# A change to a kernel

A Trainium2 kernel in Tile. Each change is traced through the code before it is run; then its result is given, and at the end why.

## The inputs

The reference program's inputs, by name, type and shape:

~~~text
L0_attn_x: float32 [2, 1024, 128]
L0_attn_ln_scale: float32 [128]
L0_attn_ln_bias: float32 [128]
L0_attn_wq: float32 [128, 128]
L0_attn_wk: float32 [128, 128]
L0_attn_wv: float32 [128, 128]
L0_ffn_gate_W: float32 [128, 8]
L0_ffn_W1: float32 [8, 128, 64]
L0_ffn_b1: float32 [8, 64]
L0_ffn_W2: float32 [8, 64, 128]
L0_ffn_b2: float32 [8, 128]
L0_ffn_Ws1: float32 [128, 64]
L0_ffn_bs1: float32 [64]
L0_ffn_Ws2: float32 [64, 128]
L0_ffn_bs2: float32 [128]
L0_ffn_route_scale: float32 []
L1_attn_Wq: float32 [128, 1024]
L1_attn_Wk: float32 [128, 512]
L1_attn_Wv: float32 [128, 512]
L1_attn_Wo: float32 [1024, 128]
L1_ffn_scale: float32 [128]
L1_ffn_gate_w: float32 [16, 128]
L1_ffn_gate_b: float32 [16]
L1_ffn_mlp1_w: float32 [16, 256, 128]
L1_ffn_mlp1_b: float32 [16, 256]
L1_ffn_mlp2_w: float32 [16, 128, 128]
L1_ffn_mlp2_b: float32 [16, 128]
~~~

## The kernel

This version passes the check below. Parts that the changes do not touch are left out, as marked.

~~~python
import math
from collections import Counter, defaultdict
from itertools import islice
from contextlib import ExitStack
import concourse.bass as bass
import concourse.tile as tile
from concourse import mybir
from concourse.masks import make_identity
F32 = mybir.dt.float32
F32R = mybir.dt.float32r
I32 = mybir.dt.int32
AF = mybir.ActivationFunctionType
ALU = mybir.AluOpType
AX = mybir.AxisListType
PE = mybir.EngineType.PE
PSUM = bass.MemoryType.PSUM
DRAM = bass.MemoryType.DRAM
D = 128
B = 2
T = 1024
NCHUNK = 4
CH = 512
TPC = 4
ORDER = """
# ... lines 25 to 28 left out
APART = (3, 4, 6, 7, 12, 14, 15, 18, 21, 22, 24, 26, 27, 28, 29, 30, 31)
INV_SQRT_D = 1.0 / float(D) ** 0.5
def cols(t, w=128):
    return slice(t * w, (t + 1) * w)
def run(*gens):
    for g in gens:
        for _ in g:
            pass
class Side:
    def __init__(self, net=None):
        self.q = []
        self.net = net
    def add(self, gen):
        self.q.append(gen)
    def step(self, n=1):
        while n > 0 and self.q:
            with ExitStack() as ctx:
                if self.net is not None:
                    for ins in self.net.marks.values():
                        ctx.enter_context(self.net.tc.issue_after(ins.ins))
                if next(self.q[0], self) is self:
                    self.q.pop(0)
                else:
                    n -= 1
    def drain(self):
        while self.q:
            self.step()
class Net:
    def __init__(self, tc, aps):
        self.tc = tc
        self.nc = tc.nc
        self.a = aps
    def pool(self, ctx, name, bufs=1, space=None, side=None):
        kw = {} if space is None else {"space": space}
        if space is not DRAM:
            kw["reuse_waits"] = "tile"
        if side is not None:
            kw["side"] = side
        return ctx.enter_context(self.tc.tile_pool(name=name, bufs=bufs, **kw))
    def setup(self, ctx):
# ... lines 69 to 71 left out
        self.nx = Counter()
        self.psu = None
        self.early = True
        self.const = self.pool(ctx, "const")
        self.small = self.pool(ctx, "small", 4)
# ... lines 77 to 80 left out
        self.psy = self.pool(ctx, "psy", 1, PSUM)
        self.x = [self.const.tile([128, TPC, D], F32, name=f"x_{c}") for c in range(NCHUNK)]
# ... lines 83 to 86 left out
        self.ident = self.const.tile([128, 128], F32, name="ident")
        make_identity(nc, self.ident)
        ones = self.tok.tile([128, CH], F32, tag="xT", name="ones")
        nc.vector.memset(ones, 1.0)
        self.ones_r = self.const.tile([128, 128], F32R, name="ones_r")
        nc.vector.tensor_copy(self.ones_r, ones[:, 0:128])
        self.ones = ones
    def pt(self, shape, name):
        return self.pst.tile(shape, F32, tag="t", name=name)
    def rsqrt(self, v, n, name):
        nc = self.nc
        y = self.small.tile([128, n], F32, tag="rsy", name=f"rs_{name}")
        w = self.small.tile([128, n], F32, tag="rsw", name=f"rw_{name}")
        nc.vector.tensor_single_scalar(w.bitcast(I32), v.bitcast(I32), 1, ALU.logical_shift_right)
        nc.vector.tensor_scalar(y.bitcast(I32), w.bitcast(I32), -1.0, float(0x5F3759DF), ALU.mult, ALU.add)
        for _ in range(3):
            nc.vector.tensor_mul(w, y, y)
            nc.vector.scalar_tensor_tensor(w, w, -0.5, v, ALU.mult, ALU.mult)
            nc.vector.scalar_tensor_tensor(y, w, 1.5, y, ALU.add, ALU.mult)
        return y
    def stats(self, srcs, name):
        nc = self.nc
        n = len(srcs)
        st = self.small.tile([128, n, nc.vector.BN_STATS_DIM], F32, tag="bnst", name=f"bs_{name}")
        mv = self.small.tile([128, n, 2], F32, tag="bnmv", name=f"mv_{name}")
        for i, src in enumerate(srcs):
            nc.vector.bn_stats(st[:, i, :], src)
            nc.vector.bn_aggr(mv[:, i, :], st[:, i, :])
            if i % 2 == 1:
                yield
        return mv
    def layer_norm(self, dsts, srcs, name, mul=1.0, eps=1e-5):
# ... lines 119 to 121 left out
        v = self.small.tile([128, n], F32, tag="rsv", name=f"rv_{name}")
# ... lines 123 to 125 left out
        for i in range(n):
# ... lines 127 to 129 left out
            if i % 2 == 1:
                yield
    def split(self, dst, src, lo=None):
        nc = self.nc
        nc.scalar.copy(dst[0], src)
        (lo or nc.vector).tensor_sub(dst[1], src, dst[0].bitcast(F32))
    def mm3(self, out, lhs, rhs, start=True, stop=True):
        for i, (l, r) in enumerate(((0, 0), (0, 1), (1, 0))):
            self.nc.tensor.matmul(out, lhsT=lhs[l], rhs=rhs[r], start=start and i == 0, stop=stop and i == 2)
    def transposes(self, dst, src):
        for t in range(TPC):
            self.nc.tensor.transpose(dst[:, cols(t)], src[:, t, :], self.ident)
    def attn0(self, ctx, cb, side_plan):
        nc, a = self.nc, self.a
        NG = 4
        wp = self.pool(ctx, "a0w")
        self.hot_r = wp.tile([128, CH], F32R, name="hot_r")
        nc.vector.tensor_copy(self.hot_r, self.ones)
        big = [self.pool(cb, "a0b0", side="right"), self.pool(ctx, "a0b1")]
        wk = self.pool(ctx, "a0wk", 2)
        ptp = self.pool(ctx, "a0pt", 8)
        ps_s = self.ps_s = self.pool(ctx, "a0s", 2, PSUM)
        def weight(name):
            return [wp.tile([128, 128], F32, name=name)] + [
                wp.tile([128, 128], F32R, name=f"{name}{i}") for i in range(2)
            ]
        wq, wk_, wq0, wk0 = (weight(x) for x in ("wq", "wk", "wq0s", "wk0s"))
        wv = wp.tile([128, 128], F32, name="wv")
        lnT = wp.tile([128, 2], F32, name="lnT")
        hm = wp.tile([128, 5], F32, name="hmask")
        mexp = [wp.tile([128, TPC, 128], F32R, name=f"mexp{i}") for i in range(2)]
        id_r = [wp.tile([128, 128], F32R, name=f"id_r{i}") for i in range(2)]
        lnsb = wp.tile([128, 2, D], F32, name="lnsb")
# ... lines 163 to 173 left out
        KS = [big[b].tile([128, NG, T], F32R, name=f"KS_{b}") for b in range(B)]
        V = [[big[b].tile([128, 4, 16, 32], F32, name=f"V_{b}_{i}") for i in range(2)] for b in range(B)]
        scratch = {}
        for k, c in [(0, 0), (1, 0), (1, 1), (0, 1), (1, 2), (1, 3), (0, 2), (0, 3)]:
            scratch[c, k] = self.dram.tile([NG, 4, 32, CH], F32, tag="a0d", name=f"{'qk'[k]}d_{c}", bufs=8)
        for c, k in list(scratch)[:3]:
            nc.sync.dma_start(out=scratch[c, k][:, :, 24:32, :], in_=self.hot_r.bitcast(F32))
        for x in mexp:
            nc.gpsimd.tensor_scalar_mul(x, self.ones.rearrange("p (t r) -> p t r", t=TPC), 0.0)
        nc.gpsimd.tensor_copy(id_r[0], self.ident)
        nc.gpsimd.tensor_scalar_mul(id_r[1], self.ident, hm[:, 4:5])
        self.load_x(2)
        self.load_x(3)
# ... lines 187 to 194 left out
        def prep_ln(cs, act=()):
# ... lines 196 to 198 left out
            v = self.small.tile([128, n], F32, tag="rsv", name=f"rv_a0_{cs[0]}")
            nc.vector.tensor_scalar(v, mv[:, :, 1], 1.000001, 1e-11, ALU.mult, ALU.add)
            rs = self.rsqrt(v, n, f"a0_{cs[0]}")
            if act:
                nm = self.small.tile([128, n], F32, tag="rsn", name=f"rn_a0_{cs[0]}")
                nc.vector.scalar_tensor_tensor(nm, mv[:, :, 0], -1.0, rs, ALU.mult, ALU.mult)
            yield
            for i, c in enumerate(cs):
                xn = xns[c] = self.tok.tile([128, TPC, D], F32, tag="xn", name=f"xn0_{c}")
                for t in range(TPC):
                    k = i * TPC + t
                    if c in act:
                        nc.scalar.activation(
                            xn[:, t, :], src[k], AF.Identity, bias=nm[:, k : k + 1], scale=rs[:, k : k + 1]
                        )
                    else:
                        nc.vector.tensor_scalar(
                            xn[:, t, :], src[k], mv[:, k, 0:1], rs[:, k : k + 1], ALU.subtract, ALU.mult
# ... lines 217 to 219 left out
        def prep_x0(c):
            tp = self.pt([128, CH], f"tp0_{c}")
            self.transposes(tp, xns[c])
            xT = self.tok.tile([128, CH], F32, tag="xT", name=f"xT0_{c}")
            xh = [self.hl.tile([128, CH], F32R, tag=f"fh{k}", name=f"xT{k}_{c}", bufs=3) for k in range(2)]
            nc.scalar.activation(xh[0], tp, AF.Identity, bias=lnT[:, 1:2], scale=lnT[:, 0:1])
            nc.vector.tensor_scalar(xT, tp, lnT[:, 0:1], lnT[:, 1:2], ALU.mult, ALU.add)
            nc.vector.tensor_sub(xh[1], xT, xh[0].bitcast(F32))
            xTs[c] = (xT, xh)
            yield
        def prep_x(c, dve=False):
            tp = self.pt([128, CH], f"tp0_{c}")
            self.transposes(tp, xns[c])
            xT = self.tok.tile([128, CH], F32, tag="xT", name=f"xT0_{c}")
            if dve:
                nc.vector.tensor_scalar(xT, tp, lnT[:, 0:1], lnT[:, 1:2], ALU.mult, ALU.add)
            else:
                nc.scalar.activation(xT, tp, AF.Identity, bias=lnT[:, 1:2], scale=lnT[:, 0:1])
            yield
            xh = [self.hl.tile([128, CH], F32R, tag=f"fh{k}", name=f"xT{k}_{c}", bufs=3) for k in range(2)]
# ... lines 240 to 242 left out
        def prep_q(c):
            p = self.pt([128, CH], f"pq_{c}")
            self.mm3(p, wq[1:], xTs[c][1])
            hl = [wk.tile([128, CH], F32R, tag=f"hl{k}", name=f"q{k}_{c}") for k in range(2)]
            self.split(hl, p)
            store(hl, (0, 0, 1), c, 0)
            if c < 2:
                qload(c)
            yield
        def qload(c):
            if c > 0:
                QM[c] = wk.tile([128, NG, CH], F32R, tag="QM", name=f"QM_{c}")
            bands(QM[c], scratch[c, 0], 0 if c else 1)
        def banded(dst, w, c, k):
            p = self.pt([128, CH], f"pb{k}_{c}")
            self.mm3(p, w[1:], xTs[c][1])
            t = wk.tile([128, CH], F32R, tag="bt", name=f"bt{k}_{c}")
            nc.scalar.activation(t, p, AF.Identity, bias=hm[:, 2 * k + 1 : 2 * k + 2], scale=hm[:, 2 * k : 2 * k + 1])
            nc.vector.tensor_sub(dst, p, t.bitcast(F32))
        def store(hl, order, c, k):
            d = scratch[c, k]
            for i, w in enumerate(order):
                nc.sync.dma_start(out=d[:, :, 8 * i : 8 * i + 8, :], in_=hl[w].bitcast(F32))
            return d
        def bands(dst, d, g0):
            nc.sync.dma_start(out=dst[:, g0:].bitcast(F32), in_=d[g0:].rearrange("g j r t -> (j r) g t"))
        def prep_k(c):
            p = self.pt([128, CH], f"pk_{c}")
            self.mm3(p, wk_[1:], xTs[c][1])
            hl = [wk.tile([128, CH], F32R, tag=f"hl{k}", name=f"k{k}_{c}") for k in range(2)]
            self.split(hl, p)
            bands(KS[c // 2][:, :, cols(c % 2, CH)], store(hl, (0, 1, 0), c, 1), 1 if c < 2 else 0)
            yield
        def prep_v(c):
            xT = xTs[c][0]
            p = self.pt([128, CH], f"pv_{c}")
            for t in range(TPC):
                nc.tensor.matmul(p[:, cols(t)], lhsT=xT[:, cols(t)], rhs=wv, start=True, stop=True)
            (nc.scalar.copy if c < 2 else nc.vector.tensor_copy)(
                V[c // 2][c % 2][:, :, :, 0:8], p.rearrange("p (t h d) -> p t h d", t=4, h=16)
            )
            yield
        def prep_res(c):
            xn = xns[c]
            nc.gpsimd.tensor_mul(xn, xn, lnsb[:, 0:1, :].to_broadcast([128, TPC, D]))
            nc.gpsimd.tensor_add(xn, xn, lnsb[:, 1:2, :].to_broadcast([128, TPC, D]))
            nc.gpsimd.tensor_add(self.x[c], self.x[c], xn)
            yield
        def prep(cs):
            yield from prep_ln(cs)
            for c in cs:
                yield from prep_x(c)
            for c in cs:
                yield from prep_k(c)
            for c in cs:
                yield from prep_q(c)
            for c in cs:
                yield from prep_v(c)
                yield from prep_res(c)
        QM = {}
        mxs = {}
        sts = []
        QX = {}
        def s_unit(n, t, h, pr):
            c, g = groups[n]
            if n not in mxs:
                mxs[n] = self.small.tile([128, 2, 4, TPC], F32, tag="mx", name=f"mx_{n}", bufs=3)
            ps = ps_s.tile([128, 2, CH], F32, tag="s", name=f"s_{n}_{t}_{h}_{pr}")
            for k in range(2):
                r = slice(32 * (2 * pr + k), 32 * (2 * pr + k) + 24)
                with ExitStack() as ctx:
                    if len(sts) > 5:
                        ctx.enter_context(self.tc.issue_after(sts[-5].ins))
                    self.last_s = nc.tensor.matmul(
                        ps[:, k, :], lhsT=QM[c][r, g, cols(t)], rhs=KS[c // 2][r, g, cols(h, CH)], start=True, stop=True
                    )
                if k == 0:
                    yield
            self.marks["V"] = nc.vector.tensor_reduce(
                mxs[n][:, h, 2 * pr : 2 * pr + 2, t : t + 1], ps, AX.X, ALU.max, negate=True
            )
        def dense(ps, k):
            for _ in range(k):
                nc.tensor.matmul(ps, lhsT=self.ones_r, rhs=self.hot_r, start=True, stop=True)
        def s_finish(n):
            m = mxs.pop(n)
            x = mexp[n % 2]
            nc.vector.tensor_tensor(
                x.rearrange("p t (j r) -> p j t r", j=4)[:, :, :, 24], m[:, 0], m[:, 1], ALU.min
            )
            def row():
                c, g = groups[n]
                ps = self.pt([128, CH], f"qx_{n}")
                nc.tensor.matmul(ps, lhsT=id_r[1], rhs=QM[c][:, g, :], start=True, stop=False)
                for t in range(TPC):
                    nc.tensor.matmul(ps[:, cols(t)], lhsT=x[:, t, :], rhs=id_r[0], start=False, stop=t == 3)
                QX[n] = wk.tile([128, CH], F32R, tag="QX", name=f"QX_{n}", bufs=3)
                nc.scalar.copy(QX[n], ps)
            due[now[0] + 4].append(row)
        pairs = [None, None]
        sts.clear()
        def st_unit(n, kt, j, wide=False):
            c, g = groups[n]
            if j % 2 == 0:
                pairs[0] = ptp.tile([128, 2, CH], F32, tag="pt", name=f"pt_{n}_{kt}_{j}")
                pairs[1] = ps_s.tile([128, 2, CH], F32, tag="s", name=f"stw_{n}_{kt}_{j}") if wide else None
            e = pairs[0][:, j % 2, :]
            w = pairs[1]
            ps = self.pt([128, CH], f"st_{n}_{kt}_{j}") if w is None else w[:, j % 2, :]
            sts.append(
                nc.tensor.matmul(
                    ps, lhsT=KS[c // 2][32 * j : 32 * j + 25, g, cols(kt)], rhs=QX[n][32 * j : 32 * j + 25, :],
                    start=True, stop=True,
                )
            )
            if w is None:
                self.marks["A"] = nc.scalar.activation(e, ps, AF.Exp, scale=INV_SQRT_D)
            elif j % 2 == 1:
                self.marks["A"] = nc.scalar.activation(pairs[0], w, AF.Exp, scale=INV_SQRT_D)
            return e
        avs = {}
        def av_half(n, kt, i, es):
            c, g = groups[n]
            if (kt, i) == (0, 0):
                avs[n] = self.psy.tile([128, CH], F32, tag="y", name=f"av_{n}")
            q = cols(i, 256)
            def av(j):
                return nc.tensor.matmul(
                    avs[n][cols(j, 32), q], lhsT=V[c // 2][kt // 4][:, kt % 4, 4 * g + j, :], rhs=es[j][:, q],
                    start=kt == 0 and i == 0, stop=kt == 7 and i == 1, tile_position=(0, 32 * j),
                )
            if (kt, i) == (0, 0):
                dense(avs[n], BURST)
            first = av(3)
            with self.tc.issue_after(first.ins):
                for j in (2, 1, 0):
                    av(j)
        def av_finish(n):
            o = wk.tile([128, CH], F32, tag="avs", name=f"avs_{n}", bufs=1)
            nc.scalar.copy(o, avs.pop(n))
            due[now[0] + 5].append(lambda: av_add(n, o))
        def av_add(n, o):
            c, g = groups[n]
            tp = self.pt([128, CH], f"avt_{n}")
            for t in range(TPC):
                nc.tensor.transpose(tp[:, cols(t)], o[:, cols(t)], self.ident)
            tv = tp.rearrange("p (t h e) -> p t h e", t=4, h=4)
            rz = self.small.tile([128, TPC, 4], F32, tag="rz", name=f"rz_{n}")
            nc.vector.reciprocal(rz, tv[:, :, :, 8])
            ov = self.small.tile([128, TPC, 4, 8], F32, tag="ov", name=f"ov_{n}", bufs=2)
            for t in range(TPC):
                nc.vector.tensor_mul(
                    ov[:, t], tv[:, t, :, 0:8], rz[:, t, :].unsqueeze(2).to_broadcast([128, 4, 8])
                )
            self.nx[("a0", c)] += 1
            xs = self.x[c][:, :, cols(g, 32)]
            nc.gpsimd.tensor_add(xs, xs, ov.rearrange("p t h e -> p t (h e)"))
        groups = [(c, g) for c in range(NCHUNK) for g in range(NG)]
        s_stream = [(n, t, h, pr) for n in range(16) for t in range(TPC) for h in range(2) for pr in range(2)]
        t_stream = [(n, kt, j) for n in range(16) for kt in range(8) for j in range(4)]
        LEAD = 19
        W0 = 22
        BURST = 5
        NW = 6
        AVLAG = 4
        hot = self.psy.tile([128, CH], F32, tag="y", name="hot")
        for _ in range(W0):
            nc.tensor.matmul(hot, lhsT=self.ones_r, rhs=self.hot_r, start=True, stop=True)
        run(prep_ln((0, 1), act=(1,)))
        run(prep_x(0), prep_x(1, True))
        QM[0] = wk.tile([128, NG, CH], F32R, tag="QM", name="QM_0")
        banded(QM[0][:, 0, :], wq0, 0, 0)
        for c in range(2):
            banded(KS[0][:, 0, cols(c, CH)], wk0, c, 1)
        side = Side(self)
        for g in (prep_k(0), prep_k(1), prep_q(0), prep_v(0), prep_v(1)):
            side.add(g)
        def warm(k):
            with self.tc.issue_after(self.last_s.ins):
                dense(hot, k)
        def s_gen():
            for n, t, h, pr in s_stream:
                yield from s_unit(n, t, h, pr)
                if (t, h, pr) == (3, 1, 1):
                    s_finish(n)
                yield
        sg = s_gen()
        now = [0]
        due = defaultdict(list)
        def tick():
            for f in due.pop(now[0], ()):
                f()
            now[0] += 1
        at = defaultdict(list)
        for n in range(16):
            for i in range(16):
                at[32 * n + 3 + AVLAG + (2 * i + 2 if i < 8 else 2 * i)].append((n, i // 2, i % 2))
        with self.tc.manual_schedule(engines={PE}):
            for u in range(2 * LEAD):
                next(sg)
                if u % 4 == 3 or u == 1:
                    warm(3 if side.q else NW)
                    side.step()
                tick()
            side.drain()
            for g in (prep_q(1), prep_res(0), prep_res(1)):
                side.add(g)
            es = {}
            over = False
            plan = {16: lambda: prep((2, 3))}
            plan.update(side_plan)
            u = 0
            while at or due:
                if over and u % 4 == 0:
                    dense(self.pt([128, CH], f"hot_{u}"), 1)
                if u in (136, 264):
                    qload(u // 128 + 1)
                if u in plan:
                    side.add(plan[u]())
                if u % (4 if u < 160 else 10 if u < 300 else 6) == 2:
                    if side.q:
                        side.step()
                        if not over and (u >= 160 or 16 < u < 54):
                            dense(self.pt([128, CH], f"hot_{u}"), 2)
                if u == 160:
                    assert not side.q
                if u < 9 and u % 2 == 0:
                    warm(2)
                if u < len(t_stream):
                    es[t_stream[u]] = st_unit(*t_stream[u], over)
                over = next(sg, True) is True
                if over and u % 4 == 1:
                    at[u + 2] = at.pop(u, []) + at.pop(u + 2, [])
                for n, kt, i in at.pop(u, ()):
                    av_half(n, kt, i, [es[n, kt, j] for j in range(4)])
                    if (kt, i) == (7, 1):
                        due[now[0] + 1].append(lambda n=n: av_finish(n))
                        if n == 7:
                            cb.close()
                tick()
                u += 1
            side.drain()
    def topk(self, sc, k, E, name):
        nc = self.nc
        n = sc.shape[1]
        idx = self.idx[:, 0:E].unsqueeze(1).to_broadcast([128, n, E])
        s1 = self.small.tile([128, n, 1], F32, tag="tk1", name=f"tk1_{name}")
        eq = self.small.tile([128, n, E], F32, tag="tk2", name=f"tk2_{name}")
        work = self.small.tile([128, n, E], F32, tag="tk3", name=f"tk3_{name}")
        sel = self.small.tile([128, n, E], F32, tag="tk4", name=f"tk4_{name}")
        first = self.small.tile([128, n, 1], F32, tag="tk5", name=f"tk5_{name}")
        for i in range(k):
            cur = sc if i == 0 else work
            m = first if i == 0 else s1
            nc.vector.tensor_reduce(m, cur, AX.X, ALU.max)
            nc.vector.tensor_tensor(eq, cur, m.to_broadcast([128, n, E]), ALU.is_equal)
# ... lines 499 to 503 left out
            if i == 0:
                nc.vector.tensor_copy(sel, eq)
            else:
                nc.vector.tensor_add(sel, sel, eq)
            yield
        return sel, first
    def normalise(self, w, E, name):
        nc = self.nc
        n = w.shape[1]
        s = self.small.tile([128, n, 1], F32, tag="nrm", name=f"nrm_{name}")
        nc.vector.tensor_reduce(s, w[:, :, 0:E], AX.X, ALU.add)
        nc.vector.reciprocal(s, s)
        nc.vector.tensor_mul(w[:, :, 0:E], w[:, :, 0:E], s.to_broadcast([128, n, E]))
    def ffn0_weights(self):
# ... lines 518 to 520 left out
        self.f0gw = wp.tile([128, 8], F32, name="f0gw")
        self.f0w1 = [wp.tile([128, 576], F32, name="f0w1")] + [wp.tile([128, 576], F32R, name=f"f0w1{i}") for i in range(2)]
        self.f0b1 = wp.tile([128, 5], F32, name="f0b1")
        self.f0w2 = wp.tile([128, 5, 128], F32, name="f0w2")
        self.f0b2 = wp.tile([9, 128], F32, name="f0b2")
        self.f0rs = wp.tile([128, 1], F32, name="f0rs")
        self.idx = self.const.tile([128, 16], F32, name="idx")
# ... lines 528 to 536 left out
    def ffn0_front(self, c):
        nc = self.nc
        E = 8
        assert self.nx[("a0", c)] == 4
        xl = self.tok.tile([128, TPC, D], F32, tag="xn", name=f"f0xl_{c}")
# ... lines 542 to 544 left out
        def pt(shape, name):
            if self.psu is not None:
                return self.psu.tile(shape, F32, tag="v", name=name, bufs=1)
            return self.pt(shape, name)
        tp = pt([128, CH], f"f0tp_{c}")
        self.transposes(tp, xl)
        xT = self.tok.tile([128, CH], F32, tag="xT", name=f"f0T_{c}")
        nc.scalar.copy(xT, tp)
        yield
        xh = [self.hl.tile([128, CH], F32R, tag=f"fh{k}", name=f"f0x{k}_{c}", bufs=3) for k in range(2)]
# ... lines 555 to 557 left out
        for t in range(TPC):
            nc.tensor.matmul(lg[:, t, :], lhsT=xT[:, cols(t)], rhs=self.f0gw, start=True, stop=True)
        sc = self.small.tile([128, TPC, E], F32, tag="f0sc", name=f"f0sc_{c}")
        nc.scalar.activation(sc, lg, AF.Exp, scale=-1.0)
        nc.vector.tensor_scalar(sc, sc, 1.0, None, ALU.add)
        nc.vector.reciprocal(sc, sc)
        nc.vector.tensor_scalar(sc, sc, self.f0rs, None, ALU.mult)
        yield
        sel, _ = yield from self.topk(sc, 2, E, f"f0_{c}")
        g = self.small.tile([128, TPC, E + 1], F32, tag="f0g", name=f"f0g_{c}")
# ... lines 568 to 573 left out
        gT = self.hl.tile([E + 1, CH], F32, tag="fgT", name=f"f0gT_{c}", bufs=3)
        nc.scalar.copy(gT, gp)
        gd = self.dram.tile([E, CH], F32, tag="f0gd", name=f"f0gd_{c}", bufs=4)
        nc.sync.dma_start(out=gd, in_=gT[0:E])
        self.f0st[c] = (xh, gT, gd)
        yield
    def ffn0_up(self, c):
        nc, wk = self.nc, self.f0k
        xh, gT, gd = self.f0st[c]
        gb = [wk.tile([128, CH], F32, tag="f0gb", name=f"f0gb_{c}_{f}", bufs=4) for f in range(4)]
        for e in range(8):
            nc.sync.dma_start(
                out=gb[e // 2][cols(e % 2, 64), :], in_=gd[e : e + 1, :].to_broadcast([64, CH])
            )
        hs = []
        for f in (4, 0, 1, 2, 3):
            m = 128 if f < 4 else 64
            if self.psu is None:
                p = self.pt([128, CH], f"f0p_{c}_{f}")
            else:
                p = self.psu.tile([128, CH], F32, tag="u", name=f"f0p_{c}_{f}", bufs=3)
            self.mm3(p[:m], [w[:, 128 * f : 128 * f + m] for w in self.f0w1[1:]], xh)
            h = wk.tile([128, CH], F32, tag="f0h", name=f"f0h_{c}_{f}", bufs=8)
            nc.scalar.activation(h[:m], p[:m], AF.Gelu, bias=self.f0b1[:m, f : f + 1])
            if f < 4:
                (nc.gpsimd if f in (0, 2) else nc.vector).tensor_mul(h, h, gb[f])
            hs.append((h, m, f))
            if self.early:
                yield
        self.f0st[c] = (gT, hs)
        yield
    def ffn0_down(self, c):
        nc = self.nc
        gT, hs = self.f0st.pop(c)
        whole = self.early
        if whole:
            y = self.psy.tile([128, TPC, D], F32, tag="y", name=f"f0y_{c}")
        for t in range(TPC):
            yt = y[:, t, :] if whole else self.pt([128, D], f"f0y_{c}_{t}")
            nc.tensor.matmul(yt, lhsT=gT[:, cols(t)], rhs=self.f0b2, start=True, stop=False)
            for h, m, f in hs:
                nc.tensor.matmul(yt, lhsT=h[:m, cols(t)], rhs=self.f0w2[:m, f, :], start=False, stop=(f == 3))
            if not whole:
                xt = self.x[c][:, t, :]
# ... lines 618 to 624 left out
    def attn1_weights(self, ctx):
# ... lines 626 to 628 left out
        self.cos = wp.tile([128, T], F32, name="cos")
        self.sin = wp.tile([128, T], F32, name="sin")
        self.cmask = wp.tile([128, 128], F32, name="cmask")
        self.bmask = wp.tile([4, 4, 1], F32, name="bmask")
        self.a1wq = [wp.tile([128, 1024], F32R, name=f"a1wq{i}") for i in range(2)]
        self.a1wk = [wp.tile([128, 512], F32R, name=f"a1wk{i}") for i in range(2)]
        self.a1wvo = [wp.tile([128, 4, 256], F32R, name=f"a1wvo{i}") for i in range(2)]
        for ws, nm, i in ((self.a1wk, "a1wk", 0), (self.a1wq, "a1wq", 0), (self.a1wq, "a1wq", 1)):
            raw = self.tok.tile([128, CH], F32, tag="xT", name=f"r_{nm}{i}")
            ld(out=raw, in_=a[nm][:, cols(i, CH)])
            yield
            self.split([w[:, cols(i, CH)] for w in ws], raw, nc.gpsimd)
            yield
        for kv in range(4):
            raw = self.tok.tile([128, CH], F32, tag="xT", name=f"r_wvo{kv}")
# ... lines 644 to 646 left out
            p = self.pt([128, 256], f"wvo_{kv}")
            nc.tensor.matmul(p, lhsT=raw[:, 0:128], rhs=raw[:, 128:384], start=True, stop=True)
            self.split([w[:, kv, :] for w in self.a1wvo], p)
            yield
# ... lines 651 to 655 left out
    def attn1_pools(self, ctx):
        self.a1x = self.pool(ctx, "a1x", 1, side="right")
        self.a1p = self.pool(ctx, "a1p", 2, side="right")
        self.a1r = self.pool(ctx, "a1r", 2, side="right")
        self.a1k = self.pool(ctx, "a1wkp", 2, side="right")
    def attn1_x(self, b):
        return [self.a1x.tile([128, 2, CH], F32R, tag=f"a1xT{k}", name=f"a1xT{k}_{b}") for k in range(2)]
    def attn1_front(self, b, xh, i):
# ... lines 664 to 666 left out
        xl = self.tok.tile([128, TPC, D], F32, tag="xn", name=f"a1xl_{c}")
# ... lines 668 to 675 left out
    def rope(self, dst, p, i, name):
        nc, wk = self.nc, self.a1r
        cs = cols(i, CH)
        A = wk.tile([128, CH], F32, tag="rA", name=f"rA_{name}", bufs=2)
        Bt = wk.tile([128, CH], F32, tag="rB", name=f"rB_{name}")
        nc.vector.tensor_mul(A, p, self.cos[:, cs])
        nc.vector.tensor_mul(Bt[0:64], p[64:128], self.sin[64:128, cs])
        nc.vector.tensor_mul(Bt[64:128], p[0:64], self.sin[0:64, cs])
        nc.gpsimd.tensor_add(A, A, Bt)
        nc.scalar.copy(dst[0], A)
        nc.gpsimd.tensor_sub(dst[1], A, dst[0].bitcast(F32))
    def attn1_proj(self, b, kv, xh):
        nc, pp = self.nc, self.a1p
        K = [pp.tile([128, T], F32R, tag=f"K{k}", name=f"K{k}_{b}_{kv}") for k in range(2)]
        Q = [pp.tile([128, 2, T], F32R, tag=f"Q{k}", name=f"Q{k}_{b}_{kv}") for k in range(2)]
        V = pp.tile([128, 8, 2, 129], F32, tag="V", name=f"V_{b}_{kv}")
        def gen():
            nc.gpsimd.memset(V[:, :, :, 128:129], 1.0)
            for i in range(2):
                assert (b, i) in self.fronts
                xi = [w[:, i, :] for w in xh]
                p = self.pt([128, CH], f"kp_{b}_{kv}_{i}")
                self.mm3(p, [w[:, cols(kv)] for w in self.a1wk], xi)
                self.rope([w[:, cols(i, CH)] for w in K], p, i, f"k_{b}_{kv}_{i}")
                yield
                for h in range(2):
                    hh = 2 * kv + h
                    p = self.pt([128, CH], f"qp_{b}_{hh}_{i}")
                    self.mm3(p, [w[:, cols(hh)] for w in self.a1wq], xi)
                    self.rope([w[:, h, cols(i, CH)] for w in Q], p, i, f"q_{b}_{hh}_{i}")
                    yield
                for j in range(2):
                    p = self.pt([128, 2, 256], f"vp_{b}_{kv}_{i}_{j}")
                    for u in range(2):
                        self.mm3(
                            p[:, u, :], [w[:, i, cols(2 * j + u)] for w in xh], [w[:, kv, :] for w in self.a1wvo]
                        )
                    k0 = 4 * i + 2 * j
                    nc.scalar.copy(V[:, k0 : k0 + 2, :, 0:128], p.rearrange("p u (h d) -> p u h d", h=2))
                    yield
        return (K, Q, V), gen()
    def rows_apart(self, b, kv, qc):
        return 16 * b + 4 * kv + qc in APART
    def attn1_s(self, kvt, b, kv, qc, res):
        nc, wk = self.nc, self.a1k
        K, Q, V = kvt
        m = self.small.tile([128, 4], F32, tag="a1m", name=f"m_{b}_{kv}_{qc}")
        for t in range(2):
            qt = 2 * qc + t
            n = (qt + 1) * 128
            for h in range(2):
                col = m[:, 2 * h + t : 2 * h + t + 1]
                ini = -3.0e38
                for k0 in range(0, n, CH):
                    k1 = min(n, k0 + CH)
                    s = self.a1s.tile([128, CH], F32, tag="s", name=f"s_{b}_{kv}_{h}_{qt}_{k0}")
                    with ExitStack() as ctx:
                        if len(self.sts1) > 4:
                            ctx.enter_context(self.tc.issue_after(self.sts1[-4].ins))
                        nc.tensor.matmul(
                            s[:, 0 : k1 - k0], lhsT=Q[0][:, h, cols(qt)], rhs=K[0][:, k0:k1], start=True, stop=True
                        )
                    w = min(n - 128, k1) - k0
                    if w > 0:
                        pm = self.small.tile([128, 1], F32, tag="pm", name=f"pm_{b}_{kv}_{h}_{qt}_{k0}")
# ... lines 741 to 749 left out
        tp = self.pt([4, 128], f"mt_{b}_{kv}_{qc}")
        nc.tensor.transpose(tp, m, self.ident)
        if self.rows_apart(b, kv, qc):
            mb = wk.tile([128, 4, 128], F32, tag="mr", name=f"mb_{b}_{kv}_{qc}", bufs=3)
            nc.scalar.copy(mb[0:4, 0, :], tp)
            md = self.dram.tile([4, 128], F32, tag="a1md", name=f"md_{b}_{kv}_{qc}", bufs=4)
            nc.sync.dma_start(out=md, in_=mb[0:4, 0, :])
# ... lines 757 to 760 left out
        r = wk.tile([4, 4, 128], F32R, tag="mr", name=f"mr_{b}_{kv}_{qc}", bufs=3)
# ... lines 762 to 764 left out
    def attn1_st(self, kvt, b, kv, qc, kt, mr):
        nc, wk = self.nc, self.a1k
        K, Q, V = kvt
        last = kt == 2 * qc + 1
        w = 128 if last else 256
        q0 = 2 * qc * 128 + 256 - w
        p = self.pt([128, 2, 256], f"st_{b}_{kv}_{qc}_{kt}")
        o = p[:, :, 256 - w :]
        apart = self.rows_apart(b, kv, qc)
        for i, (l, r) in enumerate(((0, 0), (0, 1), (1, 0))):
            k = nc.tensor.matmul(
                o, lhsT=K[l][:, cols(kt)], rhs=Q[r][:, :, q0 : q0 + w], start=i == 0, stop=apart and i == 2
            )
        self.sts1.append(k)
        self.marks["E"] = k
        mv = mr.rearrange("p (h t) q -> p h (t q)", h=2)[:, :, 256 - w :]
        if not apart:
            nc.tensor.matmul(o, lhsT=self.ones_r[0:4, :], rhs=mv, start=False, stop=True)
        e = wk.tile([128, 2, 256], F32, tag="pt", name=f"pt_{b}_{kv}_{qc}_{kt}", bufs=4)
        if apart:
# ... lines 785 to 787 left out
        self.marks["A"] = k
        if kt >= 2 * qc:
            d = e[:, :, cols(kt - 2 * qc)]
            nc.gpsimd.affine_select(d, d, [[0, 2], [1, 128]], ALU.is_ge, 0.0, base=0, channel_multiplier=-1)
        return e
    def attn1_av(self, kvt, b, kv, qc, kt, e, acc):
        nc = self.nc
        V = kvt[2]
        for t in range(2):
            qt = 2 * qc + t
            if kt > qt:
                continue
            if kt == 0:
                if t == 0:
                    o = self.a1o.tile([128, CH], F32, tag="o", name=f"o_{b}_{kv}_{qt}")
                else:
                    o = self.psy.tile([128, CH], F32, tag="y", name=f"o_{b}_{kv}_{qt}")
                acc[t] = o[:, 0:258].rearrange("p (h d) -> p h d", h=2)
            for h in range(2):
                nc.tensor.matmul(
                    acc[t][:, h, :], lhsT=e[:, h, cols(t)], rhs=V[:, kt, h, :],
                    start=(kt == 0 and h == 0), stop=(kt == qt and h == 1),
                )
            if kt == qt:
                self.nx[("a1", 2 * b + qt // 4)] += 1
                rz = self.small.tile([128, 2, 1], F32, tag="a1rz", name=f"rz_{b}_{kv}_{qt}")
                nc.vector.reciprocal(rz, acc[t][:, :, 128:129])
                xt = self.x[2 * b + qt // 4][:, qt % 4, :]
                w = self.a1k.tile([128, 2, 128], F32, tag="fin", name=f"w_{b}_{kv}_{qt}", bufs=1)
# ... lines 817 to 820 left out
    def attn1(self, first, first_gen, xh, side_plan):
# ... lines 822 to 829 left out
        def proj_stream():
            for bk in order:
                if bk == (0, 0):
                    g = first_gen
                    pdone[bk] = 5
                else:
                    if bk[1] == 0:
                        extra.drain()
# ... lines 838 to 842 left out
        def s_stream():
            for b, kv, qc in units:
                need = 5 if qc < 2 else 10
                while pdone.get((b, kv), 0) < need:
                    next(ps)
                yield from self.attn1_s(kvts[(b, kv)], b, kv, qc, mres)
        ps = proj_stream()
        next(ps)
        ss = s_stream()
        lead = 0
        lag = []
        step = 0
        for u, (b, kv, qc) in enumerate(units):
# ... lines 856 to 858 left out
            while (b, kv, qc) not in mres:
                next(ss)
                lead += 1
            mr = mres.pop((b, kv, qc))
            acc = {}
            for kt in range(2 * qc + 2):
                e = self.attn1_st(kvt, b, kv, qc, kt, mr)
                step += 1
                while lead < 13 + step * 28 // 20:
                    next(ss, None)
                    lead += 1
                k, r = divmod(max(step - 3, 0), 20)
                want = min(5, 2 * step) + 10 * k + (min(10, r * 10 // 12 + 1) if step >= 3 else 0)
                while sum(pdone.values()) - 5 < want:
                    if next(ps, 1) == 1:
                        break
                extra.step()
                lag.append((kvt, b, kv, qc, kt, e, acc))
                if len(lag) > 1:
                    self.attn1_av(*lag.pop(0))
        for args in lag:
            self.attn1_av(*args)
        extra.drain()
    def ffn1_weights(self):
        nc, a = self.nc, self.a
        wp = self.f1wp
        E = 16
        ld = nc.sync.dma_start
        self.f1w1 = [wp.tile([128, E, 128], F32R, name=f"f1w1{i}") for i in range(2)]
        self.f1w2 = [wp.tile([128, E, 128], F32R, name=f"f1w2{i}") for i in range(2)]
        self.f1gw = wp.tile([128, E], F32, name="f1gw")
        self.f1gb = wp.tile([128, E], F32, name="f1gb")
        self.f1b1 = wp.tile([128, E], F32, name="f1b1")
        self.f1b2 = wp.tile([E, 128], F32, name="f1b2")
        self.f1sc = wp.tile([128, 1], F32, name="f1sc")
# ... lines 894 to 898 left out
        for nm, ws in (("f1w1", self.f1w1), ("f1w2", self.f1w2)):
            for q in range(4):
                raw = self.tok.tile([128, CH], F32, tag="xT", name=f"{nm}r{q}").rearrange("p (e i) -> p e i", e=4)
                ld(out=raw, in_=a[nm][:, 4 * q : 4 * q + 4, :])
                h, l = [w[:, 4 * q : 4 * q + 4, :] for w in ws]
                if ws is self.f1w1:
                    self.split((h, l), raw, nc.gpsimd)
                else:
                    nc.scalar.mul(h, raw, 8.0)
                    nc.vector.scalar_tensor_tensor(l, raw, 8.0, h.bitcast(F32), ALU.mult, ALU.subtract)
# ... lines 909 to 911 left out
    def ffn1_front(self, c):
        nc = self.nc
        E = 16
# ... lines 915 to 917 left out
        v = self.small.tile([128, 2 * TPC], F32, tag="f1v", name=f"f1v_{c}")
        nc.vector.tensor_scalar(v[:, 0:TPC], mv[:, :, 1], 1e-5, None, ALU.add)
        nc.vector.scalar_tensor_tensor(v[:, TPC:], v[:, 0:TPC], 1e-5, mv[:, :, 1], ALU.mult, ALU.add)
        rs = self.rsqrt(v, 2 * TPC, f"f1_{c}")
        yield
        xl = self.tok.tile([128, TPC, D], F32, tag="xl", name=f"f1xl_{c}")
        tt = self.tok.tile([128, TPC, D], F32, tag="xn", name=f"f1tt_{c}")
# ... lines 925 to 933 left out
        xT = self.tok.tile([128, CH], F32, tag="xT", name=f"f1T_{c}")
        nc.scalar.mul(xT, tp, self.f1sc)
        yield
        xh = [self.hl.tile([128, CH], F32R, tag=f"fh{k}", name=f"f1x{k}_{c}", bufs=3) for k in range(2)]
# ... lines 938 to 940 left out
        for t in range(TPC):
            nc.tensor.matmul(lg[:, t, :], lhsT=xT[:, cols(t)], rhs=self.f1gw, start=True, stop=True)
        g = self.small.tile([128, TPC, E], F32, tag="f1g", name=f"f1g_{c}")
        nc.vector.tensor_add(g, lg, self.f1gb.unsqueeze(1).to_broadcast([128, TPC, E]))
# ... lines 945 to 953 left out
        gT = self.hl.tile([E, CH], F32, tag="fgT", name=f"f1gT_{c}", bufs=3)
        nc.scalar.copy(gT, gp)
        gd = self.dram.tile([E, CH], F32, tag="f1gd", name=f"f1gd_{c}", bufs=4)
        nc.sync.dma_start(out=gd, in_=gT)
        self.f1st[c] = (xh, gT, gd)
        yield
    def ffn1_back(self, c, wk, pu, out):
        nc = self.nc
        E = 16
        LAG, PO = 7, (1, 3)
        F7 = 7.0 / (1.0 + math.exp(-1.702 * 7.0))
        xh, gT, gd = self.f1st.pop(c)
        gbs = []
        def bcast(e):
            gb = wk.tile([128, CH], F32, tag="f1gb", name=f"f1gb_{c}_{e}", bufs=8)
            nc.sync.dma_start(out=gb, in_=gd[e : e + 1, :].to_broadcast([128, CH]))
            gbs.append(gb)
        for e in range(4):
            bcast(e)
        y = self.psy.tile([128, CH], F32, tag="y", name=f"f1y_{c}")
        nc.tensor.matmul(y, lhsT=self.f1b2, rhs=gT, start=True, stop=False)
        hs = []
        for e in range(E + LAG):
            if e + 4 < E:
                bcast(e + 4)
            if e < E:
                p = pu.tile([128, CH], F32, tag="u", name=f"f1p_{c}_{e}")
                self.mm3(p, [w[:, e, :] for w in self.f1w1], xh)
                f = wk.tile([128, CH], F32, tag="f", name=f"f1f_{c}_{e}", bufs=5)
                nc.scalar.activation(f, p, AF.Gelu_apprx_sigmoid, bias=self.f1b1[:, e : e + 1])
                nc.vector.scalar_tensor_tensor(f, f, F7, gbs[e], ALU.min, ALU.mult)
                hs.append(f)
            d = e - 1
            if 0 <= d < E:
                fs = [wk.tile([128, CH], F32R, tag=f"fs{k}", name=f"f1s{k}_{c}_{d}", bufs=8) for k in range(2)]
                self.split(fs, hs[d], nc.gpsimd if d % 5 in PO else nc.vector)
                hs[d] = fs
            d = e - LAG
            if d >= 0:
                self.mm3(y, [w[:, d, :] for w in self.f1w2], hs[d], start=False, stop=d == E - 1)
            yield
        yT = wk.tile([128, CH], F32, tag="f1yT", name=f"f1yT_{c}")
        nc.scalar.copy(yT, y)
        yield
        tp = self.pt([128, TPC, D], f"f1ytp_{c}")
        for t in range(TPC):
            nc.tensor.transpose(tp[:, t, :], yT[:, cols(t)], self.ident)
        res = self.tok.tile([128, TPC, D], F32, tag="xl", name=f"res_{c}")
        nc.vector.tensor_add(res, self.x[c], tp)
        nc.sync.dma_start(out=out[c], in_=res)
        yield
def interleave(main, *sides, ratio=1):
    s = Side()
    for g in sides:
        s.add(g)
    for _ in main:
        s.step(ratio)
    s.drain()
def held(net, gen):
    while True:
        with ExitStack() as ctx:
            for ins in net.marks.values():
                ctx.enter_context(net.tc.issue_after(ins.ins))
            if next(gen, gen) is gen:
                return
        yield
def later(gen, n):
    for _ in range(n):
        yield
    yield from gen
# ... lines 1024 to 1026 left out
    def dump():
        for c in range(NCHUNK):
            tc.nc.sync.dma_start(out=out[c], in_=n.x[c])
# ... lines 1030 to 1071 left out
                def front1():
                    xh[1] = n.attn1_x(1)
                    yield from n.attn1_front(1, xh[1], 0)
                    yield from n.attn1_front(1, xh[1], 1)
                def weights1():
                    cr.close()
                    n.f1wp = n.pool(c2, "f1w")
                    yield from n.ffn1_weights()
# ... lines 1080 to 1141 left out
def kernel(**inputs):
# ... lines 1143 to 1148 left out
    for k, v in arrays.items():
        aps[k] = nc.dram_tensor(f"in_{k}", v.shape, mybir.dt.from_np(v.dtype), kind="ExternalInput").ap()
    aps["out"] = nc.dram_tensor("out_0", (B * T, D), F32, kind="ExternalOutput").ap()
# ... lines 1152 to 1156 left out
~~~

## The check

Each version is built for the chip and then run in the instruction-level simulator with its race detector on. The run must end, and the outputs must be finite and agree with the reference within bounds. A version can fail by a data race, a semaphore race, a deadlock, NaN or inf, wrong values, a read of memory that it has not written, or a refusal by the build. The simulator fills memory that was never written with NaN and refuses most reads of bytes that still belong to an earlier tile. Tile gives a tile its slot at its first write; tiles of one tag take their slots in the order in which the code first writes them, while other ready work may be reordered; a deadlock over slots is found when the kernel is built.

## Change 1, to the kernel above

~~~diff
--- before.py
+++ after.py
@@ -324,54 +324,55 @@
         def dense(ps, k):
             for _ in range(k):
                 nc.tensor.matmul(ps, lhsT=self.ones_r, rhs=self.hot_r, start=True, stop=True)
-        def s_finish(n):
-            m = mxs.pop(n)
+        def s_finish(n, v):
+            m = mxs[n] if v == 0 else mxs.pop(n)
             x = mexp[n % 2]
+            ts = slice(2 * v, 2 * v + 2)
             nc.vector.tensor_tensor(
-                x.rearrange("p t (j r) -> p j t r", j=4)[:, :, :, 24], m[:, 0], m[:, 1], ALU.min
+                x.rearrange("p t (j r) -> p j t r", j=4)[:, :, ts, 24], m[:, 0, :, ts], m[:, 1, :, ts], ALU.min
             )
             def row():
                 c, g = groups[n]
-                ps = self.pt([128, CH], f"qx_{n}")
-                nc.tensor.matmul(ps, lhsT=id_r[1], rhs=QM[c][:, g, :], start=True, stop=False)
-                for t in range(TPC):
-                    nc.tensor.matmul(ps[:, cols(t)], lhsT=x[:, t, :], rhs=id_r[0], start=False, stop=t == 3)
-                QX[n] = wk.tile([128, CH], F32R, tag="QX", name=f"QX_{n}", bufs=3)
-                nc.scalar.copy(QX[n], ps)
+                ps = self.pt([128, 256], f"qx_{n}_{v}")
+                nc.tensor.matmul(ps, lhsT=id_r[1], rhs=QM[c][:, g, cols(v, 256)], start=True, stop=False)
+                for t in range(2):
+                    nc.tensor.matmul(ps[:, cols(t)], lhsT=x[:, 2 * v + t, :], rhs=id_r[0], start=False, stop=t == 1)
+                QX[n, v] = wk.tile([128, 256], F32R, tag="QX", name=f"QX_{n}_{v}", bufs=4)
+                nc.scalar.copy(QX[n, v], ps)
             due[now[0] + 4].append(row)
         pairs = [None, None]
         sts.clear()
-        def st_unit(n, kt, j, wide=False):
+        def st_unit(n, v, kt, pr, wide=False):
             c, g = groups[n]
-            if j % 2 == 0:
-                pairs[0] = ptp.tile([128, 2, CH], F32, tag="pt", name=f"pt_{n}_{kt}_{j}")
-                pairs[1] = ps_s.tile([128, 2, CH], F32, tag="s", name=f"stw_{n}_{kt}_{j}") if wide else None
-            e = pairs[0][:, j % 2, :]
+            if pr == 0:
+                pairs[0] = ptp.tile([128, 2, CH], F32, tag="pt", name=f"pt_{n}_{v}_{kt}")
+                pairs[1] = ps_s.tile([128, 2, CH], F32, tag="s", name=f"stw_{n}_{v}_{kt}") if wide else None
+            e = pairs[0][:, pr, :]
             w = pairs[1]
-            ps = self.pt([128, CH], f"st_{n}_{kt}_{j}") if w is None else w[:, j % 2, :]
-            sts.append(
-                nc.tensor.matmul(
-                    ps, lhsT=KS[c // 2][32 * j : 32 * j + 25, g, cols(kt)], rhs=QX[n][32 * j : 32 * j + 25, :],
-                    start=True, stop=True,
+            ps = self.pt([128, CH], f"st_{n}_{v}_{kt}_{pr}") if w is None else w[:, pr, :]
+            for k in range(2):
+                r = slice(64 * pr + 32 * k, 64 * pr + 32 * k + 25)
+                mm = nc.tensor.matmul(
+                    ps[:, cols(k, 256)], lhsT=KS[c // 2][r, g, cols(kt)], rhs=QX[n, v][r, :], start=True, stop=True
                 )
-            )
+            sts.append(mm)
             if w is None:
                 self.marks["A"] = nc.scalar.activation(e, ps, AF.Exp, scale=INV_SQRT_D)
-            elif j % 2 == 1:
+            elif pr == 1:
                 self.marks["A"] = nc.scalar.activation(pairs[0], w, AF.Exp, scale=INV_SQRT_D)
             return e
         avs = {}
-        def av_half(n, kt, i, es):
+        def av_half(n, v, kt, es):
             c, g = groups[n]
-            if (kt, i) == (0, 0):
+            begin = (v, kt) == (0, 0)
+            if begin:
                 avs[n] = self.psy.tile([128, CH], F32, tag="y", name=f"av_{n}")
-            q = cols(i, 256)
             def av(j):
                 return nc.tensor.matmul(
-                    avs[n][cols(j, 32), q], lhsT=V[c // 2][kt // 4][:, kt % 4, 4 * g + j, :], rhs=es[j][:, q],
-                    start=kt == 0 and i == 0, stop=kt == 7 and i == 1, tile_position=(0, 32 * j),
+                    avs[n][cols(j, 32), cols(v, 256)], lhsT=V[c // 2][kt // 4][:, kt % 4, 4 * g + j, :],
+                    rhs=es[j // 2][:, cols(j % 2, 256)], start=begin, stop=(v, kt) == (1, 7), tile_position=(0, 32 * j),
                 )
-            if (kt, i) == (0, 0):
+            if begin:
                 dense(avs[n], BURST)
             first = av(3)
             with self.tc.issue_after(first.ins):
@@ -399,12 +400,12 @@
             nc.gpsimd.tensor_add(xs, xs, ov.rearrange("p t h e -> p t (h e)"))
         groups = [(c, g) for c in range(NCHUNK) for g in range(NG)]
         s_stream = [(n, t, h, pr) for n in range(16) for t in range(TPC) for h in range(2) for pr in range(2)]
-        t_stream = [(n, kt, j) for n in range(16) for kt in range(8) for j in range(4)]
-        LEAD = 19
+        t_stream = [(n, v, kt, pr) for n in range(16) for v in range(2) for kt in range(8) for pr in range(2)]
+        LEAD = 11
         W0 = 22
         BURST = 5
         NW = 6
-        AVLAG = 4
+        AVLAG = 2
         hot = self.psy.tile([128, CH], F32, tag="y", name="hot")
         for _ in range(W0):
             nc.tensor.matmul(hot, lhsT=self.ones_r, rhs=self.hot_r, start=True, stop=True)
@@ -423,8 +424,8 @@
         def s_gen():
             for n, t, h, pr in s_stream:
                 yield from s_unit(n, t, h, pr)
-                if (t, h, pr) == (3, 1, 1):
-                    s_finish(n)
+                if t % 2 == 1 and (h, pr) == (1, 1):
+                    s_finish(n, t // 2)
                 yield
         sg = s_gen()
         now = [0]
@@ -436,7 +437,7 @@
         at = defaultdict(list)
         for n in range(16):
             for i in range(16):
-                at[32 * n + 3 + AVLAG + (2 * i + 2 if i < 8 else 2 * i)].append((n, i // 2, i % 2))
+                at[32 * n + 3 + AVLAG + (2 * i + 2 if i < 8 else 2 * i)].append((n, i // 8, i % 8))
         with self.tc.manual_schedule(engines={PE}):
             for u in range(2 * LEAD):
                 next(sg)
@@ -473,9 +474,9 @@
                 over = next(sg, True) is True
                 if over and u % 4 == 1:
                     at[u + 2] = at.pop(u, []) + at.pop(u + 2, [])
-                for n, kt, i in at.pop(u, ()):
-                    av_half(n, kt, i, [es[n, kt, j] for j in range(4)])
-                    if (kt, i) == (7, 1):
+                for n, v, kt in at.pop(u, ()):
+                    av_half(n, v, kt, [es[n, v, kt, pr] for pr in range(2)])
+                    if (v, kt) == (1, 7):
                         due[now[0] + 1].append(lambda n=n: av_finish(n))
                         if n == 7:
                             cb.close()
~~~

### Trace

1. The diff, hunk by hunk.
   - `s_finish(n, v)`: reads half of `mx` (`ts = slice(2*v, 2*v+2)`), writes column 24 of two of the four t-planes of `mexp[n % 2]`, and pops `mxs` only at v = 1.
   - `row()`: PSUM tag "t" at [128, 256], `QX[n, v]` at [128, 256], tag "QX" from 3 to 4 buffers.
   - `st_unit(n, v, kt, pr)`: two matmuls per call into the two 256-column halves of one `ps`; one `sts` entry per call; tags "pt" and "s".
   - `av_half(n, v, kt, es)`: reads two `es` entries; start at (0, 0), stop at (1, 7); tag "y" of `psy`.
   - Constants: `t_stream` reordered, `LEAD` 19 to 11, `AVLAG` 4 to 2.
   - `s_gen`: calls `s_finish` after t = 1 and t = 3.
   - `at` entries become (n, i // 8, i % 8); the consumer is renamed to match.

2. `s_finish` shapes. `m` is [128, 2, 4, TPC], so `m[:, 0, :, ts]` is [128, 4, 2]. The output `[:, :, ts, 24]` of "p j t r" is also [128, 4, 2]. Are these columns written before v = 0 reads them? `s_stream` has t outside h and pr, so after (t, h, pr) = (1, 1, 1) every h and pr of t = 0, 1 has been reduced. The pop waits for v = 1. Shapes and producers agree.

3. Row timing. A unit takes two `next(sg)` calls. (n, v) finishes at call 32n + 16v + 15, and `row` runs four ticks later, at now = 32n + 16v + 19. The prelude makes 22 calls. (0, 0) therefore runs at prelude tick 19, before main u = 0. (0, 1) runs at now = 35, main u = 13, and its first reader is `st_unit(0, 1, 0, 0)` at u = 16. In general the row runs at u = 32n + 16v − 3 and is read from 32n + 16v. For n = 15, v = 1 that is 493 against 496. `QX[n, v]` exists each time. Four buffers cover the current and the next entry; a slot returns 64 units later.

4. Accumulation in `row`. The first matmul covers all 256 columns with start=True, then t = 0 and 1 add their 128 columns with start=False. `x[:, 2*v+t, :]` selects the planes just written. The halves of one n use separate PSUM tiles, so neither start disturbs the other. Values hold.

5. `QM` slots (two buffers). `qload(2)` at u = 136 replaces QM_0; its last S read is call 127, u = 105, and its last row is at u = 109. `qload(3)` at u = 264 replaces QM_1; the last S read is u = 233 and the last row u = 237. No reader follows the replacement. Later S groups also find their data: n = 4 begins at u = 106, after `prep_q(1)` at u = 2.

6. Prelude with 22 trips. Side steps fall at u = 1, 3, 7, 11, 15, 19. Five generators with one yield each need five productive steps, and `side.drain()` follows. n = 1 starts S at call 32, main u = 10, after the drain. Groups 1 to 3 of QM_0 and KS_0 are loaded by code issued earlier.

7. `st_unit` addresses. pr = 0 takes rows 0:25 and 32:57; pr = 1 takes 64:89 and 96:121. Both matmuls of a call write `ps[:, cols(k, 256)]`, and `ps` is 512 fp32, exactly one bank. Does the second start=True harm the first half? The Trainium skill's PSUM page says it clears bits and not data, and no later add goes to the first half, so values stay.
   A second question: may the two writes overlap in time? Their K of 25 at rows 0 and 32 places them in different row tiles, with all 128 output partitions shared. The skill's PSUM page says that two TensorE writes from different row tiles of one tiling mode into one bank and quadrant raise a collision, and nothing in `for k in range(2)` separates them. In the old code each j had its own bank. This is a bank conflict, if the run gets that far.

8. `av_half` operands. `es[j // 2][:, cols(j % 2, 256)]` matches j = 2*pr + k. Keys: `es[n, v, kt, pr]` is made at u = 32n + 16v + 2kt + pr, so i = 8v + kt is complete at 32n + 2i + 1, before its `at` index of at least 32n + 2i + 5. Does start=True only at (0, 0) suffice for columns 256:512? The first start clears the whole bank for its quadrant, and the v = 1 columns then overwrite on first touch. But `dense(avs[n], BURST)` sets bits for all columns first; `av(j)` with start=True clears them again in each of the four quadrants. The values are right.

9. Wide tail. Call 512 ends the generator at u = 490, so `over` reaches `st_unit` at u = 491 with pr = 1. There `pairs[1]` is still None from u = 490. The wide form begins at u = 492 with pr = 0. No mixed pair.

10. `psy` with AVLAG = 2. The pool is `self.pool(ctx, "psy", 1, PSUM)`, one slot for tag "y". `hot` holds it from the warm-up matmuls. The first `at` key is 32*0 + 3 + 2 + (0 + 2) = 7. At u = 7, `av_half(0, 0, 0, ...)` creates `avs[0]`, tag "y", and `dense(avs[0], BURST)` is its first write.
    Is `hot` finished by then? `if u < 9 and u % 2 == 0: warm(2)` runs at u = 0, 2, 4, 6 and 8. The trip u = 8 issues `dense(hot, 2)` after `avs[0]` was first written. With AVLAG = 4 the first key was 9, so u = 8 was the last use of `hot` and came first.

11. What this order does. `avs[0]` needs the only slot, which is freed when every accessor of `hot` is done. Two of those accessors are the u = 8 matmuls. They are on TensorE, inside `manual_schedule(engines={PE})`, behind the `avs[0]` write in the code's order. The write waits for the release, the release waits for the u = 8 matmuls, and those stand behind the write. No other slot exists, and neither tile() call overrides `bufs`. The cycle is independent of timing.

12. `cb.close()`. It now follows (7, 1, 7) at u = 259; the last `st_unit` for n = 7 is u = 255, and S for n < 8 ended at u = 233. Nothing reads KS_0 or V_0 later. The contents of `side_plan` are left out, so nothing is concluded about them.

13. Weighing. Two faults stand: the cycle on the one "y" slot between `hot` at u = 8 and `avs[0]` at u = 7, and the two row tiles sharing a bank in `st_unit`. The second needs a run. The first is certain and met while slots are assigned at build time, so the forecast is a deadlock reported by the build.

Verdict before the run: it deadlocks (chance of passing: 2 in 100).

### Result

The version deadlocked.

~~~text
DeadlockException: Deadlock detected!
Tile av_0_511 (needed by I-512, InstMatmult from kernel.py::326) is waiting for a slot of tag 'y' of pool 'psy' (bufs=1); all of that tag's slots are held by hot_203.
If the tiles on a line above must be live at the same time, raise bufs= for their tag or give some of them another tag.
  line 1153, in kernel: with tile.TileContext(nc, schedule_with_timeline_sim=True) as tc:
~~~

## Trying a fix

Steps 10 and 11 found it: `av_0_511` waits for `hot_203`, the only 'y' slot, because `warm(2)` at u = 8 follows `avs[0]` at u = 7. Warming must stop at u = 6. Step 7's row tiles sharing a bank are mended too, by giving each bank one j.

~~~diff
--- before.py
+++ after.py
@@ -343,21 +343,22 @@
         pairs = [None, None]
         sts.clear()
-        def st_unit(n, v, kt, pr, wide=False):
+        def st_unit(n, v, kp, j, wide=False):
             c, g = groups[n]
-            if pr == 0:
-                pairs[0] = ptp.tile([128, 2, CH], F32, tag="pt", name=f"pt_{n}_{v}_{kt}")
-                pairs[1] = ps_s.tile([128, 2, CH], F32, tag="s", name=f"stw_{n}_{v}_{kt}") if wide else None
-            e = pairs[0][:, pr, :]
+            if j % 2 == 0:
+                pairs[0] = ptp.tile([128, 2, CH], F32, tag="pt", name=f"pt_{n}_{v}_{kp}_{j}")
+                pairs[1] = ps_s.tile([128, 2, CH], F32, tag="s", name=f"stw_{n}_{v}_{kp}_{j}") if wide else None
+            e = pairs[0][:, j % 2, :]
             w = pairs[1]
-            ps = self.pt([128, CH], f"st_{n}_{v}_{kt}_{pr}") if w is None else w[:, pr, :]
+            ps = self.pt([128, CH], f"st_{n}_{v}_{kp}_{j}") if w is None else w[:, j % 2, :]
+            r = slice(32 * j, 32 * j + 25)
             for k in range(2):
-                r = slice(64 * pr + 32 * k, 64 * pr + 32 * k + 25)
                 mm = nc.tensor.matmul(
-                    ps[:, cols(k, 256)], lhsT=KS[c // 2][r, g, cols(kt)], rhs=QX[n, v][r, :], start=True, stop=True
+                    ps[:, cols(k, 256)], lhsT=KS[c // 2][r, g, cols(2 * kp + k)], rhs=QX[n, v][r, :],
+                    start=True, stop=True,
                 )
             sts.append(mm)
             if w is None:
                 self.marks["A"] = nc.scalar.activation(e, ps, AF.Exp, scale=INV_SQRT_D)
-            elif pr == 1:
+            elif j % 2 == 1:
                 self.marks["A"] = nc.scalar.activation(pairs[0], w, AF.Exp, scale=INV_SQRT_D)
             return e
@@ -371,5 +372,5 @@
                 return nc.tensor.matmul(
                     avs[n][cols(j, 32), cols(v, 256)], lhsT=V[c // 2][kt // 4][:, kt % 4, 4 * g + j, :],
-                    rhs=es[j // 2][:, cols(j % 2, 256)], start=begin, stop=(v, kt) == (1, 7), tile_position=(0, 32 * j),
+                    rhs=es[j][:, cols(kt % 2, 256)], start=begin, stop=(v, kt) == (1, 7), tile_position=(0, 32 * j),
                 )
             if begin:
@@ -401,5 +402,5 @@
         groups = [(c, g) for c in range(NCHUNK) for g in range(NG)]
         s_stream = [(n, t, h, pr) for n in range(16) for t in range(TPC) for h in range(2) for pr in range(2)]
-        t_stream = [(n, v, kt, pr) for n in range(16) for v in range(2) for kt in range(8) for pr in range(2)]
+        t_stream = [(n, v, kp, j) for n in range(16) for v in range(2) for kp in range(4) for j in range(4)]
         LEAD = 11
         W0 = 22
@@ -468,5 +469,5 @@
                 if u == 160:
                     assert not side.q
-                if u < 9 and u % 2 == 0:
+                if u < 7 and u % 2 == 0:
                     warm(2)
                 if u < len(t_stream):
@@ -476,5 +477,5 @@
                     at[u + 2] = at.pop(u, []) + at.pop(u + 2, [])
                 for n, v, kt in at.pop(u, ()):
-                    av_half(n, v, kt, [es[n, v, kt, pr] for pr in range(2)])
+                    av_half(n, v, kt, [es[n, v, kt // 2, j] for j in range(4)])
                     if (v, kt) == (1, 7):
                         due[now[0] + 1].append(lambda n=n: av_finish(n))
~~~

The last `dense(hot, 2)` is now at u = 6, before `avs[0]` at u = 7, so the slot can be released. Both matmuls of an `st_unit` call use one row tile. Operands for kt are complete by 32n + 2i + 3, before `at` at 32n + 2i + 5 or later; a "pt" tile is last read within 10 units, and 8 slots span 16. Slots of the left-out `pst` and `side_plan` remain the risk. Chance of passing: 83 in 100.

The patched version passed the check.

The pass confirms that ending `warm(2)` at u = 6 cures the deadlock; two warming matmuls are given up. `AVLAG = 4` would also mend it, by a first key of 9. The one-`j` banks, which no run tested alone, delay an even kt's operands by two units. "last read within 10 units" is false in the tail: the shift by `at[u + 2]` makes it 11, below 16. The patched version was not run on a chip.

## Why change 1 failed

The deciding rule is that a tag with one slot hands it on only after the last accessor of its holder, so no such accessor may stand behind the next tile's first write on an engine kept in code order. It comes from the message together with `manual_schedule(engines={PE})`. Before the change `AVLAG = 4` protected these lines: the first key was 3 + 4 + 2 = 9, after u = 8.

On a chip. The build stops while the instructions are being ordered, so no program exists and nothing reaches a chip.

The trace in hindsight. The forecast before the first run was right, by the real cause: steps 10 and 11 decided it. Step 12 left `side_plan` open, and nothing rested on it.

The runs do not settle step 7. The build stopped before the two row tiles in one bank could be run, and the patched version no longer has them. The skill's PSUM page supports the conflict.

To carry over. When a change moves the first write of a tile in a one-buffer tag, or the last use of the tile that holds the slot, on an engine kept in code order, compute both trips and compare them, including filler matmuls bounded by a separate constant such as `u < 9`.
